# A change to a kernel

A Trainium2 kernel in raw Bass. Each change is traced through the code before it is run; then its result is given, and at the end why.

## The kernel

This version passes the check below. Lines that stand in the diff are not repeated here, as marked.

~~~python
from contextlib import ExitStack
import concourse.bass as bass
from concourse import mybir
ALU = mybir.AluOpType
ACT = mybir.ActivationFunctionType
F32 = mybir.dt.float32
P = 128
# ... lines 8 to 31 stand in the diff
    R = xprojT.shape[1]
    DR = dtprojT.shape[0]
    NS = (R - DR) // 2
    DC = per_channel.shape[2] - NS - 3
    RANK = factors.shape[0]
    ET = DI // P
    TT = L // P
    KT = DM // P
# ... lines 40 to 55 stand in the diff
        def sem(name):
            return ctx.enter_context(nc.semaphore(name))
        ident = sb("ident", [P, P])
        w_in = sb("w_in", [P, KT, DI])
        w_xp = sb("w_xp", [P, ET, R])
        w_dt = sb("w_dt", [DR, DI])
        chan = sb("chan", [P, ET, DC + 3 + NS])
        taps = chan[:, :, 0:DC]
        b_conv, b_dt, skip = (chan[:, :, DC + i] for i in range(3))
        a_log = chan[:, :, DC + 3:]
        a_neg = sb("a_neg", [P, ET, NS])
        bias_row = sb("bias_row", [P, DI])
        eps = sb("eps", [P, 1])
        w_ffn = sb("w_ffn", [P, ET, DI])
        xin = sb("xin", [P, 2, ET, L])
# ... lines 71 to 77 stand in the diff
        c_row = sb("c_row", [P, NS, L])
        stats = sb("stats", [P, ET, 6])
        mv = sb("mv", [P, ET, 2])
        rstd = sb("rstd", [P, ET])
        lnv = sb("lnv", [P, ET])
        nmr = sb("nmr", [P, ET])
        bx_t = sb("bx_t", [P, 2, TT, DI])
# ... lines 85 to 96 stand in the diff
        c_dram = nc.dram_tensor("c_scratch", [NB, NS, L], F32, kind="Internal").ap()
        w_proj_in = sem("w_proj_in")
        w_small_in = sem("w_small_in")
        ctx_in = sem("ctx_in")
# ... lines 101 to 107 stand in the diff
        a_exp = sem("a_exp")
        a_ready = sem("a_ready")
        projected = sem("projected")
        tap_now = sem("tap_now")
        tap_past = sem("tap_past")
        u_ready = sem("u_ready")
        z_stats = sem("z_stats")
        z_mv = sem("z_mv")
        z_ln = sem("z_ln")
        z_rstd = sem("z_rstd")
        z_nmr = sem("z_nmr")
        zs_ready = sem("zs_ready")
        xp_done = sem("xp_done")
        xd_ready = sem("xd_ready")
# ... lines 122 to 127 stand in the diff
        delta_ready = sem("delta_ready")
        du_ready = sem("du_ready")
        dut_done = sem("dut_done")
        dut_ready = sem("dut_ready")
        bank_free = [sem(f"bank_free{i}") for i in range(2)]
# ... lines 133 to 139 stand in the diff
        y_skip = sem("y_skip")
        y_gated = sem("y_gated")
        yt_done = sem("yt_done")
        x1_ready = sem("x1_ready")
        x1_stats = sem("x1_stats")
        x1_mv = sem("x1_mv")
        x1_ln = sem("x1_ln")
        x1_rstd = sem("x1_rstd")
        x1_biased = sem("x1_biased")
        h_ready = sem("h_ready")
        ht_done = sem("ht_done")
        ht_ready = sem("ht_ready")
        ffn_done = sem("ffn_done")
        out_ready = sem("out_ready")
        block = ctx.enter_context(nc.Block())
# ... lines 155 to 161 stand in the diff
            sp.dma_start(w_xp[:], xprojT.rearrange("(k p) r -> p k r", p=P)).then_inc(w_proj_in, 16)
            sp.dma_start(w_dt[:], dtprojT).then_inc(w_proj_in, 16)
            sp.dma_start(bias_row[:], ffn_bias.rearrange("(o e) -> o e", o=1).broadcast_to([P, DI])).then_inc(
                w_small_in, 16)
            for r in range(RANK):
                if r >= 2:
                    sp.wait_ge(f_added, r - 1)
                sp.dma_start(prod[:, 4 * (r % 2):4 * (r % 2) + 4],
                             factors[r].rearrange("(k p) e -> p k e", p=P)).then_inc(f_in[r % 2], 16)
            def load_c(b):
# ... lines 172 to 201 stand in the diff
            for r in range(1, RANK):
                if r == 1:
                    pool.wait_ge(f_in[0], 16)
                pool.wait_ge(f_in[r % 2], 16 * (r // 2 + 1))
                first = prod[:, 0:4] if r == 1 else w_ffn[:]
                if r > 1:
                    pool.wait_ge(f_added, r)
# ... lines 209 to 245 stand in the diff
                k = ET * b + e
                act.wait_ge(projected, k + 1)
                if e == 0 and b:
# ... lines 249 to 279 stand in the diff
                    nc.scalar.copy(bt[:, b % 2], spare[q % 2][:, 0:TT * R].rearrange("p (j r) -> p j r", r=R)
                                   ).then_inc(bt_ready, 1)
# ... lines 282 to 293 stand in the diff
                    nc.scalar.copy(du_t[:, b % 2, :, j * P:(j + 1) * P],
# ... lines 295 to 308 stand in the diff
                    q = use[kind, b, j]
                    if k >= 2:
                        act.wait_ge(ffn_done, k - 1)
                    nc.scalar.copy(h_t[:, j % 2], spare[q % 2][:].rearrange("p (k t) -> p k t", t=P)).then_inc(
# ... lines 313 to 357 stand in the diff
                dve.wait_ge(x_in, 16 * (b + 1))
                if b:
                    dve.wait_ge(zs_ready, ET * b)
                for e in range(ET):
                    nc.vector.bn_stats(stats[:, e], xin[:, b % 2, e]).then_inc(z_stats, 1)
                for e in range(ET):
                    dve.wait_ge(z_stats, ET * b + e + 1)
                    nc.vector.bn_aggr(mv[:, e], stats[:, e]).then_inc(z_mv, 1)
            def z_shift(b):
                dve.wait_ge(z_rstd, b + 1)
                dve.wait_ge(z_mv, ET * (b + 1))
                nc.vector.scalar_tensor_tensor(out=nmr[:], in0=mv[:, :, 0], scalar=-1.0, in1=rstd[:], op0=ALU.mult,
                                               op1=ALU.mult).then_inc(z_nmr, 1)
            def conv(b, pair):
                for s in range(1, DC):
                    for e in pair:
                        k = ET * b + e
                        if s == 1:
                            dve.wait_ge(tap_now, k + 1)
                        else:
                            dve.wait_ge(tap_past, (DC - 1) * (ET * b + pair[0]) + 2 * (s - 2) + (e - pair[0]) + 1)
                        q = use["conv", b, e]
                        last = nc.vector.scalar_tensor_tensor(
                            out=work[:, e, s:], in0=spare[q % 2][:, :L - s], scalar=taps[:, e, DC - 1 - s:DC - s],
                            in1=work[:, e, s:], op0=ALU.mult, op1=ALU.add).then_inc(tap_past, 1)
                dve.wait_ge(tap_past, (DC - 1) * (ET * b + pair[-1] + 1))
                for e in pair:
# ... lines 385 to 397 stand in the diff
                    if b:
                        dve.wait_ge(c_stored, 16 * b)
                        dve.wait_ge(dt_done, ET * b)
                        dve.wait_ge(bt_done, b)
                    nc.vector.tensor_copy(xdbl[:], spare[q % 2][0:R, :]).then_inc(xd_ready, 1)
                    dve.wait_ge(xd_ready, b + 1)
                    dve.sem_inc(bank_free[q % 2], 1)
                elif kind == "dt":
                    q = use[kind, b, j]
# ... lines 407 to 442 stand in the diff
                    dve.wait_ge(ffn_done, k + 1)
                    dve.wait_ge(x1_biased, k + 1)
                    nc.vector.scalar_tensor_tensor(out=xin[:, b % 2, j], in0=spare[q % 2][:], scalar=FFN_SCALE,
                                                   in1=xin[:, b % 2, j], op0=ALU.mult, op1=ALU.add).then_inc(
# ... lines 447 to 498 stand in the diff
                if q >= 2:
                    pe.wait_ge(bank_free[q % 2], q // 2)
                if kind == "conv":
# ... lines 502 to 508 stand in the diff
                    for e in range(ET):
                        pe.wait_ge(u_ready, ET * b + e + 1)
                        last = nc.tensor.matmul(bank[0:R, :], w_xp[:, e], u[:, b % 2, e], start=(e == 0),
                                                stop=(e == ET - 1))
                    last.then_inc(xp_done, 1)
                elif kind == "bt":
                    pe.wait_ge(xd_ready, b + 1)
                    for t in range(TT):
                        last = nc.tensor.transpose(bank[:, t * R:(t + 1) * R], xdbl[:, t * P:(t + 1) * P],
                                                   ident[0:R, 0:R])
                    last.then_inc(bt_done, 1)
                elif kind == "dt":
                    pe.wait_ge(xd_ready, b + 1)
                    nc.tensor.matmul(bank[:], w_dt[:, j * P:(j + 1) * P], xdbl[0:DR, :], start=True,
                                     stop=True).then_inc(dt_done, 1)
                elif kind == "dut":
                    pe.wait_ge(du_ready, k + 1)
                    for t in range(TT):
                        last = nc.tensor.transpose(bank[:, t * P:(t + 1) * P], work[:, j, t * P:(t + 1) * P], ident[:])
                    last.then_inc(dut_done, 1)
                elif kind == "yt":
                    for e in range(ET):
                        pe.wait_ge(y_gated, ET * b + e + 1)
                        last = nc.tensor.transpose(bank[:, e * P:(e + 1) * P], u[:, b % 2, e, j * P:(j + 1) * P],
                                                   ident[:])
                    last.then_inc(yt_done, 1)
# ... lines 535 to 541 stand in the diff
                    pe.wait_ge(ht_ready, k + 1)
                    pe.wait_ge(f_added, RANK)
                    for c in range(ET):
# ... lines 545 to 588 stand in the diff
    import numpy as np
    import concourse.bacc as bacc
    from concourse.bass_utils import run_bass_kernel_spmd
    channels = np.concatenate([L0_xattn_conv_w, np.reshape(L0_xattn_conv_b, (-1, 1)),
                               np.reshape(L0_xattn_dt_proj_b, (-1, 1)), np.reshape(L0_xattn_D, (-1, 1)),
                               L0_xattn_A_log], axis=1)
    arrays = dict(
        x=np.ascontiguousarray(x),
        ctxT=np.ascontiguousarray(np.transpose(ctx_1024, (0, 2, 1))),
        winT=np.ascontiguousarray(np.transpose(L0_xattn_in_proj_w)),
        per_channel=np.ascontiguousarray(channels.reshape(-1, P, channels.shape[1]).transpose(1, 0, 2)),
        xprojT=np.ascontiguousarray(np.transpose(L0_xattn_x_proj_w)),
        dtprojT=np.ascontiguousarray(np.transpose(L0_xattn_dt_proj_w)),
        factors=np.ascontiguousarray(L0_ffn_factors),
        ffn_bias=np.ascontiguousarray(L0_ffn_bias),
        identity=np.eye(P, dtype=np.float32),
    )
    nc = bacc.Bacc("TRN2", target_bir_lowering=False, num_devices=1)
    args = [nc.dram_tensor(n, arrays[n].shape, mybir.dt.from_np(arrays[n].dtype), kind="ExternalInput").ap()
            for n in _INS]
    out = nc.dram_tensor("out", x.shape, F32, kind="ExternalOutput").ap()
    ssm_ffn_kernel(nc, *args, out)
    r = run_bass_kernel_spmd(nc, [arrays], core_ids=[0])
    return r.results[0]["out"]
~~~

## The check

Each version is built for the chip and then run in the instruction-level simulator with its race detector on. The run must end, and the outputs must be finite and agree with the reference within bounds. A version can fail by a data race, a semaphore race, a deadlock, NaN or inf, wrong values, a read of memory that it has not written, or a refusal by the build. The simulator fills memory that was never written with NaN and refuses most reads of bytes that still belong to an earlier tile. The race detector takes semaphore waits and drains, with what follows from them, as order. Queue order serves between TensorE's matmuls and transposes, except in the row-tile case below; on another engine it does not order a compute instruction's write after an earlier compute instruction's read, whatever the distance. It also counts as data races, when nothing orders them, two engines on one PSUM bank and 32-partition quadrant, reads included; two matmuls from different row tiles of one tiling mode into one bank and quadrant; and two Pool instructions in which different Q7 cores both read or both write the same 16 partitions, the cores being counted from each operand's start partition. A wait on an engine's compute instruction covers its earlier compute instructions. Most reads of SBUF or PSUM bytes last written under another tensor's name are refused, padding included.

## Change 1, to the kernel above

~~~diff
--- before.py
+++ after.py
@@ -8,24 +8,29 @@
 LN_EXP = "natural_log_exp_and_others"
 LN_EPS = 1e-5
 SOFTPLUS_LINEAR = 30.0
-def plan(batches, tiles, pairs):
-    def project(b, part):
-        if not 0 <= b < batches:
-            return []
-        if part == 0:
-            return [("conv", b, e) for e in range(tiles)]
-        return [("xproj", b, 0), ("bt", b, 0)] + [("dt", b, e) for e in range(tiles)] + [("dut", b, e) for e in range(tiles)]
-    def feed(b, half):
-        if not 0 <= b < batches:
-            return []
-        js = range(half * tiles // 2, (half + 1) * tiles // 2)
-        return [("yt", b, j) for j in js] + [("ht", b, j) for j in js] + [("ffn", b, j) for j in js]
-    steps = {-1: [[], project(0, 0) + project(0, 1)]}
-    for b in range(batches):
-        steps[b] = [[("gate", b - 1, e) for e in range(tiles)] if b else [],
-                    feed(b - 1, 0) + feed(b - 1, 1), project(b + 1, 0), project(b + 1, 1)]
-    steps[batches] = [[("gate", batches - 1, e) for e in range(tiles)], feed(batches - 1, 0) + feed(batches - 1, 1)]
-    return steps
+NEXT, OWN, LAST = 1, 0, -1
+OFFSET = dict(conv=NEXT, usilu=NEXT, xproj=NEXT, bt=NEXT, dt=NEXT, soft=NEXT, dut=NEXT,
+              zstat=OWN, zshift=OWN, gatesilu=OWN,
+              skip=LAST, gate=LAST, yt=LAST, rstd=LAST, norm=LAST, bias=LAST, ht=LAST, ffn=LAST)
+PE_POINTS = {0: [("conv", 0)], 1: [("conv", 1)], 5: [("yt", 0)], 6: [("yt", 1)], 7: [("yt", 2)], 8: [("yt", 3)],
+             9: [("conv", 2)], 10: [("conv", 3)], 13: [("ht", 0)], 14: [("ht", 1)], 15: [("ffn", 0)],
+             16: [("xproj", 0)], 17: [("ffn", 1)], 18: [("bt", 0)], 19: [("dt", 0)], 20: [("dt", 1)],
+             21: [("dt", 2)], 22: [("dt", 3)], 23: [("ht", 2)], 24: [("ht", 3)], 25: [("ffn", 2)],
+             26: [("ffn", 3)], 27: [("dut", 0)], 28: [("dut", 1)], 29: [("dut", 2)], 30: [("dut", 3)]}
+ACT_POINTS = {2: [("conv", 0), ("conv", 1)], 9: [("rstd", 0), ("rstd", 1)], 10: [("rstd", 2), ("rstd", 3)],
+              12: [("conv", 2), ("conv", 3)], 14: [("zshift", 0), ("usilu", 0), ("gatesilu", 0)], 15: [("ht", 0)],
+              16: [("ht", 1)], 20: [("bt", 0)], 21: [("dt", 0)], 22: [("dt", 1)], 23: [("dt", 2)], 24: [("dt", 3)],
+              25: [("ht", 2)], 26: [("ht", 3)], 28: [("dut", 0)], 29: [("dut", 1)], 30: [("dut", 2)],
+              31: [("dut", 3)]}
+DVE_POINTS = {1: [("skip", 0), ("skip", 1)], 2: [("skip", 2), ("skip", 3)], 3: [("conv", 0)],
+              4: [("gate", e) for e in range(4)], 5: [("zstat", 0)], 6: [("yt", 0)], 7: [("yt", 1)], 8: [("yt", 2)],
+              9: [("yt", 3)], 11: [("norm", 0), ("norm", 1)], 12: [("conv", 2)], 14: [("zshift", 0), ("norm", 2)],
+              15: [("norm", 3)], 16: [("ffn", 0)], 17: [("xproj", 0)], 18: [("ffn", 1)], 20: [("dt", 0)],
+              21: [("dt", 1)], 22: [("dt", 2)], 23: [("dt", 3), ("soft", 0)], 24: [("soft", 1)], 25: [("soft", 2)],
+              26: [("soft", 3), ("ffn", 2)], 27: [("ffn", 3)]}
+POOL_POINTS = {7: [("bias", 0)], 8: [("bias", 1)], 9: [("bias", 2)], 10: [("bias", 3)]}
+def stages_at(points, step, point, batches):
+    return [(kind, step + OFFSET[kind], j) for kind, j in points.get(point, ()) if 0 <= step + OFFSET[kind] < batches]
 def ssm_ffn_kernel(nc, x, ctxT, winT, per_channel, xprojT, dtprojT, factors, ffn_bias, identity, out):
     NB, L, DI = x.shape
     DM = ctxT.shape[1]
@@ -40,16 +45,19 @@
     FFN_SCALE = float(RANK) ** -0.5
     assert L == DI == 512 and NS % 4 == 0 and ET == TT == 4
     UB = NS * ET
-    PAIRS = NS // 2
-    SEGMENTS = [(0, 1), (1, 3), (3, 6), (6, 8)]
-    assert SEGMENTS[-1][1] == PAIRS
+    POINTS = UB // 2
+    GROUPS = 4
+    NG = NS // GROUPS
     SDBU = 2
-    SDA = 8
-    SST = 4
-    SPR = 8
-    steps = plan(NB, ET, PAIRS)
-    in_psum = [s for k in sorted(steps) for part in steps[k] for s in part if s[0] != "gate"]
-    use = {s: q for q, s in enumerate(in_psum)}
+    SDA = 2 * ET
+    SST = ET
+    SPR = 2 * ET
+    STEPS = range(-1, NB + 1)
+    use = {}
+    for b in STEPS:
+        for point in range(POINTS):
+            for s in stages_at(PE_POINTS, b, point, NB):
+                use[s] = len(use)
     with ExitStack() as ctx:
         def sb(name, shape):
             return ctx.enter_context(nc.sbuf_tensor(name, shape, F32))
@@ -71,7 +79,8 @@
         u = sb("u", [P, 2, ET, L])
         delta = sb("delta", [P, 2, ET, L])
         work = sb("work", [P, ET, L])
-        zs = sb("zs", [P, 2, ET, L])
+        ctx_t = sb("ctx_t", [P, KT, L])
+        zs = sb("zs", [P, ET, L])
         xdbl = sb("xdbl", [R, L])
         bt = sb("bt", [P, 2, TT, R])
         du_t = sb("du_t", [P, 2, TT, DI])
@@ -85,12 +94,12 @@
         decay = sb("decay", [P, SDA, L])
         state = sb("state", [P, SST, L])
         prod = sb("prod", [P, SPR, L])
-        h = sb("h", [P, 2, DI])
+        h = sb("h", [P, TT, DI])
         h_t = sb("h_t", [P, 2, ET, P])
-        stats2 = sb("stats2", [P, 2, 6])
-        mv2 = sb("mv2", [P, 2, 2])
-        lnv2 = sb("lnv2", [P, 2])
-        rstd2 = sb("rstd2", [P, 2])
+        stats2 = sb("stats2", [P, TT, 6])
+        mv2 = sb("mv2", [P, TT, 2])
+        lnv2 = sb("lnv2", [P, TT])
+        rstd2 = sb("rstd2", [P, TT])
         dbu = [ctx.enter_context(nc.psum_tensor(f"dbu{i}", [P, L], F32)) for i in range(SDBU)]
         acc = [ctx.enter_context(nc.psum_tensor(f"acc{i}", [P, L], F32)) for i in range(ET)]
         spare = [ctx.enter_context(nc.psum_tensor(f"spare{i}", [P, L], F32)) for i in range(2)]
@@ -101,7 +110,7 @@
         x_in = sem("x_in")
         f_in = [sem(f"f_in{i}") for i in range(2)]
         c_stored = sem("c_stored")
-        c_in = [sem(f"c_in{i}") for i in range(len(SEGMENTS))]
+        c_in = [sem(f"c_in{i}") for i in range(GROUPS)]
         stored = sem("stored")
         f_added = sem("f_added")
         eps_set = sem("eps_set")
@@ -122,6 +131,7 @@
         bt_done = sem("bt_done")
         bt_ready = sem("bt_ready")
         dt_done = sem("dt_done")
+        dt_biased = sem("dt_biased")
         dt_capped = sem("dt_capped")
         dt_exp = sem("dt_exp")
         dt_ln = sem("dt_ln")
@@ -133,7 +143,6 @@
         bx_ready = sem("bx_ready")
         decay_ready = sem("decay_ready")
         dbu_ready = sem("dbu_ready")
-        pool_turn = sem("pool_turn")
         scanned = sem("scanned")
         multiplied = sem("multiplied")
         summed = sem("summed")
@@ -155,7 +164,7 @@
         @block.sync
         def _(sp):
             sp.dma_start(w_in[:], winT.rearrange("(k p) e -> p k e", p=P)).then_inc(w_proj_in, 16)
-            sp.dma_start(zs[:, 0, 0:KT], ctxT[0].rearrange("(k p) t -> p k t", p=P)).then_inc(ctx_in, 16)
+            sp.dma_start(ctx_t[:], ctxT[0].rearrange("(k p) t -> p k t", p=P)).then_inc(ctx_in, 16)
             sp.dma_start(chan[:], per_channel).then_inc(w_small_in, 16)
             sp.dma_start(xin[:, 0], x[0].rearrange("(k p) t -> p k t", p=P)).then_inc(x_in, 16)
             sp.dma_start(ident[:], identity).then_inc(w_proj_in, 16)
@@ -172,30 +181,32 @@
                 sp.wait_ge(xd_ready, b + 1)
                 sp.dma_start(c_dram[b], xdbl[DR + NS:R, :]).then_inc(c_stored, 16)
                 sp.wait_ge(c_stored, 16 * (b + 1))
-                for g, (p0, p1) in enumerate(SEGMENTS):
+                for g in range(GROUPS):
+                    rows = slice(NG * g, NG * (g + 1))
                     if b:
-                        sp.wait_ge(multiplied, UB * (b - 1) + 2 * ET * p1)
-                    rows = slice(2 * p0, 2 * p1)
-                    sp.dma_start(c_row[:, rows], c_dram[b:b + 1, rows].broadcast_to([P, 2 * (p1 - p0), L])
-                                 ).then_inc(c_in[g], 16)
-            def store_out(b):
-                for j in range(TT):
+                        sp.wait_ge(multiplied, UB * (b - 1) + ET * NG * (g + 1))
+                    sp.dma_start(c_row[:, rows], c_dram[b:b + 1, rows].broadcast_to([P, NG, L])).then_inc(c_in[g], 16)
+            def load_x(b):
+                if b >= 2:
+                    sp.wait_ge(stored, 16 * TT * (b - 1))
+                sp.dma_start(xin[:, b % 2], x[b].rearrange("(k p) t -> p k t", p=P)).then_inc(x_in, 16)
+            def store_out(b, tiles):
+                for j in tiles:
                     sp.wait_ge(out_ready, TT * b + j + 1)
                     sp.dma_start(out[b, j * P:(j + 1) * P, :], xin[:, b % 2, j]).then_inc(stored, 16)
+            load_x(1)
             load_c(0)
             for b in range(NB):
                 if b + 1 < NB:
-                    if b:
-                        sp.wait_ge(y_gated, ET * b)
-                    sp.dma_start(zs[:, (b + 1) % 2, 0:KT], ctxT[b + 1].rearrange("(k p) t -> p k t", p=P)).then_inc(ctx_in, 16)
+                    sp.wait_ge(projected, ET * (b + 1))
+                    sp.dma_start(ctx_t[:], ctxT[b + 1].rearrange("(k p) t -> p k t", p=P)).then_inc(ctx_in, 16)
                 if b:
-                    store_out(b - 1)
+                    store_out(b - 1, range(TT))
+                    if b + 1 < NB:
+                        load_x(b + 1)
                 if b + 1 < NB:
-                    if b:
-                        sp.wait_ge(stored, 16 * TT * b)
-                    sp.dma_start(xin[:, (b + 1) % 2], x[b + 1].rearrange("(k p) t -> p k t", p=P)).then_inc(x_in, 16)
                     load_c(b + 1)
-            store_out(NB - 1)
+            store_out(NB - 1, range(TT))
             sp.wait_ge(stored, 16 * TT * NB)
         @block.gpsimd
         def _(pool):
@@ -209,37 +220,25 @@
                 nc.gpsimd.tensor_tensor(w_ffn[:], first, prod[:, 4 * (r % 2):4 * (r % 2) + 4], ALU.add).then_inc(
                     f_added, 2 if r == 1 else 1)
             pool.wait_ge(f_added, RANK)
-            def states(b, g, n, odd):
-                for e in range(ET):
-                    unit = UB * b + ET * n + e
-                    slot = 4 * odd + e
-                    pool.wait_ge(scanned, unit + 1)
-                    if not (isinstance(n, int) and b == 0 and n < 2):
-                        pool.wait_ge(summed, unit - SPR + 1)
-                    pool.wait_ge(c_in[g], 16 * (b + 1))
-                    pool.sem_inc(pool_turn, 1)
-                    nc.gpsimd.tensor_tensor(prod[:, slot], state[:, e], c_row[:, bass.ds(n, 1), :].rearrange(
-                        "p o t -> p (o t)"), ALU.mult).then_inc(multiplied, 1)
+            def unit(b, n, e):
+                k = UB * b + ET * n + e
+                if e == 0 and n % NG == 0:
+                    pool.wait_ge(c_in[n // NG], 16 * (b + 1))
+                pool.wait_ge(scanned, k + 1)
+                if k >= SPR:
+                    pool.wait_ge(summed, k - SPR + 1)
+                nc.gpsimd.tensor_tensor(prod[:, k % SPR], state[:, e], c_row[:, n], ALU.mult).then_inc(multiplied, 1)
             def stage(kind, b, j):
-                if kind == "yt":
+                if kind == "bias":
                     pool.wait_ge(x1_ready, TT * b + j + 1)
-                    nc.gpsimd.tensor_tensor(xin[:, b % 2, j], h[:, j % 2], bias_row[:], ALU.add).then_inc(x1_biased, 1)
-            for b in range(NB):
-                for g, (p0, p1) in enumerate(SEGMENTS):
-                    if g == 0:
-                        states(b, g, 0, 0)
-                        for s in steps[b][0]:
-                            stage(*s)
-                        states(b, g, 1, 1)
-                    else:
-                        with pool.Fori(p0, p1) as i:
-                            states(b, g, i * 2, 0)
-                            states(b, g, i * 2 + 1, 1)
-                    if g < 3:
-                        for s in steps[b][g + 1]:
-                            stage(*s)
-            for s in steps[NB][1]:
-                stage(*s)
+                    nc.gpsimd.tensor_tensor(xin[:, b % 2, j], h[:, j], bias_row[:], ALU.add).then_inc(x1_biased, 1)
+            for b in STEPS:
+                for point in range(POINTS):
+                    if 0 <= b < NB:
+                        for k in (2 * point, 2 * point + 1):
+                            unit(b, k // ET, k % ET)
+                    for s in stages_at(POOL_POINTS, b, point, NB):
+                        stage(*s)
         @block.scalar
         def _(act):
             def copy_conv(b, e):
@@ -249,31 +248,30 @@
                     act.wait_ge(dut_done, ET * b)
                 nc.scalar.activation(work[:, e], spare[use["conv", b, e] % 2][:], ACT.Copy,
                                      scale=taps[:, e, DC - 1:DC]).then_inc(tap_now, 1)
-            def silus(b):
-                nc.scalar.preload_act_table_set(LN_EXP)
-                act.wait_ge(z_mv, ET * (b + 1))
-                nc.scalar.activation(lnv[:], mv[:, :, 1], ACT.Ln, bias=eps[:, 0:1]).then_inc(z_ln, 1)
-                act.wait_ge(z_ln, b + 1)
-                nc.scalar.activation(rstd[:], lnv[:], ACT.Exp, scale=-0.5).then_inc(z_rstd, 1)
-                for e in range(ET):
-                    act.wait_ge(tap_past, (DC - 1) * (ET * b + (e | 1) + 1))
-                    if e == 0 and b >= 2:
-                        act.wait_ge(yt_done, TT * (b - 1))
-                    nc.scalar.activation(u[:, b % 2, e], work[:, e], ACT.Silu, bias=b_conv[:, e:e + 1]).then_inc(
-                        u_ready, 1)
-                act.wait_ge(z_nmr, b + 1)
-                act.wait_ge(projected, ET * (b + 1))
-                if b >= 2:
-                    act.wait_ge(y_gated, ET * (b - 1))
-                for e in range(ET):
-                    nc.scalar.activation(zs[:, b % 2, e], xin[:, b % 2, e], ACT.Silu, scale=rstd[:, e:e + 1],
-                                         bias=nmr[:, e:e + 1]).then_inc(zs_ready, 1)
             def stage(kind, b, j):
                 k = ET * b + j
                 if kind == "conv":
                     copy_conv(b, j)
-                    if j == ET - 1:
-                        silus(b)
+                elif kind == "zshift":
+                    act.wait_ge(z_mv, ET * (b + 1))
+                    nc.scalar.activation(lnv[:], mv[:, :, 1], ACT.Ln, bias=eps[:, 0:1]).then_inc(z_ln, 1)
+                    act.wait_ge(z_ln, b + 1)
+                    nc.scalar.activation(rstd[:], lnv[:], ACT.Exp, scale=-0.5).then_inc(z_rstd, 1)
+                elif kind == "usilu":
+                    for e in range(ET):
+                        act.wait_ge(tap_past, (DC - 1) * (ET * b + (e | 1) + 1))
+                        if e == 0 and b >= 2:
+                            act.wait_ge(yt_done, TT * (b - 1))
+                        nc.scalar.activation(u[:, b % 2, e], work[:, e], ACT.Silu, bias=b_conv[:, e:e + 1]).then_inc(
+                            u_ready, 1)
+                elif kind == "gatesilu":
+                    act.wait_ge(z_nmr, b + 1)
+                    if b:
+                        act.wait_ge(y_gated, ET * b)
+                    for e in range(ET):
+                        nc.scalar.activation(zs[:, e], xin[:, b % 2, e], ACT.Silu, scale=rstd[:, e:e + 1],
+                                             bias=nmr[:, e:e + 1]).then_inc(zs_ready, 1)
+                    nc.scalar.preload_act_table_set(LN_EXP)
                 elif kind == "bt":
                     act.wait_ge(bt_done, b + 1)
                     q = use[kind, b, j]
@@ -282,12 +280,10 @@
                     act.wait_ge(bt_ready, b + 1)
                     act.sem_inc(bank_free[q % 2], 1)
                 elif kind == "dt":
-                    if j == 0:
-                        nc.scalar.preload_act_table_set(LN_EXP)
                     act.wait_ge(dt_capped, k + 1)
-                    nc.scalar.activation(delta[:, b % 2, j], delta[:, b % 2, j], ACT.Exp).then_inc(dt_exp, 1)
+                    nc.scalar.activation(work[:, j], work[:, j], ACT.Exp).then_inc(dt_exp, 1)
                     act.wait_ge(dt_exp, k + 1)
-                    nc.scalar.activation(delta[:, b % 2, j], delta[:, b % 2, j], ACT.Ln, bias=1.0).then_inc(dt_ln, 1)
+                    nc.scalar.activation(work[:, j], work[:, j], ACT.Ln, bias=1.0).then_inc(dt_ln, 1)
                 elif kind == "dut":
                     act.wait_ge(dut_done, k + 1)
                     q = use[kind, b, j]
@@ -295,14 +291,14 @@
                                    spare[q % 2][:].rearrange("p (j c) -> p j c", c=P)).then_inc(dut_ready, 1)
                     act.wait_ge(dut_ready, k + 1)
                     act.sem_inc(bank_free[q % 2], 1)
-                elif kind == "yt":
+                elif kind == "rstd":
                     act.wait_ge(x1_mv, k + 1)
-                    nc.scalar.activation(lnv2[:, j % 2:j % 2 + 1], mv2[:, j % 2, 1:2], ACT.Ln, bias=eps[:, 0:1]
+                    nc.scalar.activation(lnv2[:, j:j + 1], mv2[:, j, 1:2], ACT.Ln, bias=eps[:, 0:1]
                                          ).then_inc(x1_ln, 1)
                     act.wait_ge(x1_ln, k + 1)
-                    if k >= 2:
-                        act.wait_ge(h_ready, k - 1)
-                    nc.scalar.activation(rstd2[:, j % 2:j % 2 + 1], lnv2[:, j % 2:j % 2 + 1], ACT.Exp, scale=-0.5
+                    if b:
+                        act.wait_ge(h_ready, k - TT + 1)
+                    nc.scalar.activation(rstd2[:, j:j + 1], lnv2[:, j:j + 1], ACT.Exp, scale=-0.5
                                          ).then_inc(x1_rstd, 1)
                 elif kind == "ht":
                     act.wait_ge(ht_done, k + 1)
@@ -313,45 +309,34 @@
                         ht_ready, 1)
                     act.wait_ge(ht_ready, k + 1)
                     act.sem_inc(bank_free[q % 2], 1)
-            def states(b, n, odd):
-                if not (isinstance(n, int) and b == 0 and n < 2):
-                    act.wait_ge(dbu_ready, UB * b + ET * (n - 1))
-                for j in range(TT):
-                    nc.scalar.activation(bx_t[:, odd, j], du_t[:, b % 2, j], ACT.Copy,
-                                         scale=bt[:, b % 2, j, bass.ds(n + DR, 1)]).then_inc(bx_ready, 1)
-                for e in range(ET):
-                    unit = UB * b + ET * n + e
-                    if not (isinstance(n, int) and b == 0 and n < 2):
-                        act.wait_ge(scanned, unit - SDA + 1)
-                    nc.scalar.activation(decay[:, 4 * odd + e], delta[:, b % 2, e], ACT.Exp,
-                                         scale=a_neg[:, e, bass.ds(n, 1)]).then_inc(decay_ready, 1)
+            def unit(b, n, e):
+                k = UB * b + ET * n + e
+                if e == 0:
+                    if UB * b + ET * n >= 2 * ET:
+                        act.wait_ge(dbu_ready, UB * b + ET * (n - 1))
+                    for j in range(TT):
+                        nc.scalar.activation(bx_t[:, n % 2, j], du_t[:, b % 2, j], ACT.Copy,
+                                             scale=bt[:, b % 2, j, DR + n:DR + n + 1]).then_inc(bx_ready, 1)
+                if k >= SDA:
+                    act.wait_ge(scanned, k - SDA + 1)
+                nc.scalar.activation(decay[:, k % SDA], delta[:, b % 2, e], ACT.Exp,
+                                     scale=a_neg[:, e, n:n + 1]).then_inc(decay_ready, 1)
             nc.scalar.preload_act_table_set(LN_EXP)
             act.wait_ge(w_small_in, 16 * 2)
             nc.scalar.activation(a_neg[:], a_log, ACT.Exp).then_inc(a_exp, 1)
             act.wait_ge(eps_set, 1)
-            for s in steps[-1][1]:
-                stage(*s)
-            act.wait_ge(a_ready, 1)
-            for b in range(NB):
-                act.wait_ge(delta_ready, ET * (b + 1))
-                act.wait_ge(dut_ready, ET * (b + 1))
-                act.wait_ge(bt_ready, b + 1)
-                for g, (p0, p1) in enumerate(SEGMENTS):
-                    nc.scalar.preload_act_table_set(LN_EXP)
-                    if g == 0:
-                        states(b, 0, 0)
-                        for s in steps[b][0]:
-                            stage(*s)
-                        states(b, 1, 1)
-                    else:
-                        with act.Fori(p0, p1) as i:
-                            states(b, i * 2, 0)
-                            states(b, i * 2 + 1, 1)
-                    if g < 3:
-                        for s in steps[b][g + 1]:
-                            stage(*s)
-            for s in steps[NB][1]:
-                stage(*s)
+            for b in STEPS:
+                if 0 <= b < NB:
+                    act.wait_ge(a_ready, 1)
+                    act.wait_ge(delta_ready, ET * (b + 1))
+                    act.wait_ge(dut_ready, ET * (b + 1))
+                    act.wait_ge(bt_ready, b + 1)
+                for point in range(POINTS):
+                    if 0 <= b < NB:
+                        for k in (2 * point, 2 * point + 1):
+                            unit(b, k // ET, k % ET)
+                    for s in stages_at(ACT_POINTS, b, point, NB):
+                        stage(*s)
         @block.vector
         def _(dve):
             def z_norm(b):
@@ -385,13 +370,12 @@
                     dve.sem_inc(bank_free[use["conv", b, e] % 2], 1)
             def stage(kind, b, j):
                 k = ET * b + j
-                if kind == "conv":
-                    if j == 0:
-                        z_norm(b)
-                    if j % 2:
-                        conv(b, (j - 1, j))
-                    if j == ET - 1:
-                        z_shift(b)
+                if kind == "zstat":
+                    z_norm(b)
+                elif kind == "conv":
+                    conv(b, (j, j + 1))
+                elif kind == "zshift":
+                    z_shift(b)
                 elif kind == "xproj":
                     q = use[kind, b, j]
                     dve.wait_ge(xp_done, b + 1)
@@ -407,36 +391,45 @@
                     dve.wait_ge(dt_done, k + 1)
                     if j == 0 and b >= 2:
                         dve.wait_ge(decay_ready, UB * (b - 1))
-                    nc.vector.tensor_scalar(delta[:, b % 2, j], spare[q % 2][:], b_dt[:, j:j + 1], SOFTPLUS_LINEAR,
-                                            ALU.add, ALU.min).then_inc(dt_capped, 1)
-                    if j:
-                        soft(b, j - 1)
-                    if j == ET - 1:
-                        soft(b, j)
-                elif kind == "gate":
+                    nc.vector.tensor_scalar(delta[:, b % 2, j], spare[q % 2][:], b_dt[:, j:j + 1], None,
+                                            ALU.add).then_inc(dt_biased, 1)
+                    dve.wait_ge(dt_biased, k + 1)
+                    dve.sem_inc(bank_free[q % 2], 1)
+                    nc.vector.tensor_scalar(work[:, j], delta[:, b % 2, j], SOFTPLUS_LINEAR, None,
+                                            ALU.min).then_inc(dt_capped, 1)
+                elif kind == "soft":
+                    dve.wait_ge(dt_ln, k + 1)
+                    nc.vector.tensor_tensor(delta[:, b % 2, j], delta[:, b % 2, j], work[:, j], ALU.max).then_inc(
+                        delta_ready, 1)
+                    dve.wait_ge(delta_ready, k + 1)
+                    nc.vector.tensor_tensor(work[:, j], delta[:, b % 2, j], u[:, b % 2, j], ALU.mult).then_inc(
+                        du_ready, 1)
+                elif kind == "skip":
                     dve.wait_ge(summed, UB * (b + 1) - ET + j + 1)
                     nc.vector.scalar_tensor_tensor(out=u[:, b % 2, j], in0=u[:, b % 2, j], scalar=skip[:, j:j + 1],
                                                    in1=acc[j][:], op0=ALU.mult, op1=ALU.add).then_inc(y_skip, 1)
+                elif kind == "gate":
                     dve.wait_ge(y_skip, k + 1)
                     dve.wait_ge(zs_ready, ET * (b + 1))
-                    nc.vector.tensor_tensor(u[:, b % 2, j], u[:, b % 2, j], zs[:, b % 2, j], ALU.mult).then_inc(y_gated, 1)
+                    nc.vector.tensor_tensor(u[:, b % 2, j], u[:, b % 2, j], zs[:, j], ALU.mult).then_inc(y_gated, 1)
                 elif kind == "yt":
                     q = use[kind, b, j]
                     dve.wait_ge(yt_done, k + 1)
-                    if k >= 2:
-                        dve.wait_ge(ht_done, k - 1)
-                    nc.vector.tensor_tensor(h[:, j % 2], xin[:, b % 2, j], spare[q % 2][:], ALU.add).then_inc(
+                    if b:
+                        dve.wait_ge(ht_done, k - TT + 1)
+                    nc.vector.tensor_tensor(h[:, j], xin[:, b % 2, j], spare[q % 2][:], ALU.add).then_inc(
                         x1_ready, 1)
                     dve.wait_ge(x1_ready, k + 1)
                     dve.sem_inc(bank_free[q % 2], 1)
-                    nc.vector.bn_stats(stats2[:, j % 2], h[:, j % 2]).then_inc(x1_stats, 1)
+                    nc.vector.bn_stats(stats2[:, j], h[:, j]).then_inc(x1_stats, 1)
                     dve.wait_ge(x1_stats, k + 1)
-                    if k >= 2:
-                        dve.wait_ge(x1_ln, k - 1)
-                    nc.vector.bn_aggr(mv2[:, j % 2], stats2[:, j % 2]).then_inc(x1_mv, 1)
+                    if b:
+                        dve.wait_ge(x1_ln, k - TT + 1)
+                    nc.vector.bn_aggr(mv2[:, j], stats2[:, j]).then_inc(x1_mv, 1)
+                elif kind == "norm":
                     dve.wait_ge(x1_rstd, k + 1)
                     dve.wait_ge(x1_biased, k + 1)
-                    nc.vector.tensor_scalar(h[:, j % 2], h[:, j % 2], mv2[:, j % 2, 0:1], rstd2[:, j % 2:j % 2 + 1],
+                    nc.vector.tensor_scalar(h[:, j], h[:, j], mv2[:, j, 0:1], rstd2[:, j:j + 1],
                                             ALU.subtract, ALU.mult).then_inc(h_ready, 1)
                 elif kind == "ffn":
                     q = use[kind, b, j]
@@ -447,52 +440,28 @@
                                                        out_ready, 1)
                     dve.wait_ge(out_ready, k + 1)
                     dve.sem_inc(bank_free[q % 2], 1)
-            def soft(b, j):
-                k = ET * b + j
-                q = use["dt", b, j]
-                dve.wait_ge(dt_ln, k + 1)
-                nc.vector.scalar_tensor_tensor(out=delta[:, b % 2, j], in0=spare[q % 2][:], scalar=b_dt[:, j:j + 1],
-                                               in1=delta[:, b % 2, j], op0=ALU.add, op1=ALU.max).then_inc(
-                                                   delta_ready, 1)
-                dve.wait_ge(delta_ready, k + 1)
-                dve.sem_inc(bank_free[q % 2], 1)
-                nc.vector.tensor_tensor(work[:, j], delta[:, b % 2, j], u[:, b % 2, j], ALU.mult).then_inc(du_ready, 1)
-            def states(b, n, odd):
-                for e in range(ET):
-                    unit = UB * b + ET * n + e
-                    dve.wait_ge(decay_ready, unit + 1)
-                    dve.wait_ge(dbu_ready, unit + 1)
-                    if not (isinstance(n, int) and b == 0 and n == 0):
-                        dve.wait_ge(multiplied, unit - SST + 1)
-                    nc.vector.tensor_tensor_scan(state[:, e], decay[:, 4 * odd + e], dbu[e % SDBU][:], 0.0, ALU.mult,
-                                                 ALU.add).then_inc(scanned, 1)
+            def unit(b, n, e):
+                k = UB * b + ET * n + e
+                dve.wait_ge(decay_ready, k + 1)
+                dve.wait_ge(dbu_ready, k + 1)
+                if k >= SST:
+                    dve.wait_ge(multiplied, k - SST + 1)
+                nc.vector.tensor_tensor_scan(state[:, e], decay[:, k % SDA], dbu[k % SDBU][:], 0.0, ALU.mult,
+                                             ALU.add).then_inc(scanned, 1)
             nc.vector.memset(eps[:], LN_EPS).then_inc(eps_set, 1)
             dve.wait_ge(w_small_in, 16 * 2)
             dve.wait_ge(a_exp, 1)
             nc.vector.tensor_scalar(a_neg[:], a_neg[:], -1.0, None, ALU.mult).then_inc(a_ready, 1)
-            for s in steps[-1][1]:
-                stage(*s)
-            for b in range(NB):
-                for g, (p0, p1) in enumerate(SEGMENTS):
-                    if g == 0:
-                        states(b, 0, 0)
-                        for s in steps[b][0]:
-                            stage(*s)
-                        states(b, 1, 1)
-                    else:
-                        with dve.Fori(p0, p1) as i:
-                            states(b, i * 2, 0)
-                            states(b, i * 2 + 1, 1)
-                    if g < 3:
-                        for s in steps[b][g + 1]:
-                            stage(*s)
-            for s in steps[NB][0] + steps[NB][1]:
-                stage(*s)
+            for b in STEPS:
+                for point in range(POINTS):
+                    if 0 <= b < NB:
+                        for k in (2 * point, 2 * point + 1):
+                            unit(b, k // ET, k % ET)
+                    for s in stages_at(DVE_POINTS, b, point, NB):
+                        stage(*s)
         @block.tensor
         def _(pe):
             def stage(kind, b, j):
-                if kind == "gate":
-                    return
                 k = ET * b + j
                 q = use[kind, b, j]
                 bank = spare[q % 2]
@@ -502,7 +471,7 @@
                     if j == 0:
                         pe.wait_ge(ctx_in, 16 * (b + 1))
                     for c in range(KT):
-                        last = nc.tensor.matmul(bank[:], w_in[:, c, j * P:(j + 1) * P], zs[:, b % 2, c], start=(c == 0),
+                        last = nc.tensor.matmul(bank[:], w_in[:, c, j * P:(j + 1) * P], ctx_t[:, c], start=(c == 0),
                                                 stop=(c == KT - 1))
                     last.then_inc(projected, 1)
                 elif kind == "xproj":
@@ -535,7 +504,7 @@
                 elif kind == "ht":
                     pe.wait_ge(h_ready, k + 1)
                     for c in range(ET):
-                        last = nc.tensor.transpose(bank[:, c * P:(c + 1) * P], h[:, j % 2, c * P:(c + 1) * P],
+                        last = nc.tensor.transpose(bank[:, c * P:(c + 1) * P], h[:, j, c * P:(c + 1) * P],
                                                    ident[:])
                     last.then_inc(ht_done, 1)
                 elif kind == "ffn":
@@ -545,44 +514,38 @@
                         last = nc.tensor.matmul(bank[:], h_t[:, j % 2, c], w_ffn[:, c], start=(c == 0),
                                                 stop=(c == ET - 1))
                     last.then_inc(ffn_done, 1)
-            def states(b, n, odd, first=False, sums=True):
-                for e in range(ET):
-                    unit = UB * b + ET * n + e
-                    if e == 0:
-                        pe.wait_ge(bx_ready, UB * b + TT * (n + 1))
-                    if not (isinstance(n, int) and b == 0 and n == 0 and e < SDBU):
-                        pe.wait_ge(scanned, unit - SDBU + 1)
-                    for t in range(TT):
-                        last = nc.tensor.transpose(dbu[e % SDBU][:, t * P:(t + 1) * P],
-                                                   bx_t[:, odd, t, e * P:(e + 1) * P], ident[:])
-                    last.then_inc(dbu_ready, 1)
-                    if sums:
-                        add(b, n - 1, 1 - odd, e, start=first)
-            def add(b, n, odd, e, start=False, stop=False):
-                pe.wait_ge(multiplied, UB * b + ET * n + e + 1)
-                if start and b:
+            def unit(b, n, e):
+                k = UB * b + ET * n + e
+                if e == 0:
+                    pe.wait_ge(bx_ready, UB * b + TT * (n + 1))
+                if k >= SDBU:
+                    pe.wait_ge(scanned, k - SDBU + 1)
+                for t in range(TT):
+                    last = nc.tensor.transpose(dbu[k % SDBU][:, t * P:(t + 1) * P],
+                                               bx_t[:, n % 2, t, e * P:(e + 1) * P], ident[:])
+                last.then_inc(dbu_ready, 1)
+            def add(b, n, e):
+                k = UB * b + ET * n + e
+                pe.wait_ge(multiplied, k + 1)
+                if n == 0 and b:
                     pe.wait_ge(y_skip, ET * (b - 1) + e + 1)
-                nc.tensor.matmul(acc[e][:], ident[:], prod[:, 4 * odd + e], start=start, stop=stop).then_inc(summed, 1)
+                nc.tensor.matmul(acc[e][:], ident[:], prod[:, k % SPR], start=(n == 0),
+                                 stop=(n == NS - 1)).then_inc(summed, 1)
             pe.wait_ge(w_proj_in, 16 * 4)
-            for s in steps[-1][1]:
-                stage(*s)
-            for b in range(NB):
-                for g, (p0, p1) in enumerate(SEGMENTS):
-                    if g == 0:
-                        states(b, 0, 0, sums=False)
-                        states(b, 1, 1, first=True)
-                    else:
-                        with pe.Fori(p0, p1) as i:
-                            states(b, i * 2, 0)
-                            states(b, i * 2 + 1, 1)
-                    if g == 3:
-                        for e in range(ET):
-                            add(b, NS - 1, 1, e, stop=True)
-                    if g < 3:
-                        for s in steps[b][g + 1]:
-                            stage(*s)
-            for s in steps[NB][1]:
-                stage(*s)
+            for b in STEPS:
+                if b == NB:
+                    for e in range(ET):
+                        add(NB - 1, NS - 1, e)
+                for point in range(POINTS):
+                    if 0 <= b < NB:
+                        for k in (2 * point, 2 * point + 1):
+                            unit(b, k // ET, k % ET)
+                            if k >= ET:
+                                add(b, k // ET - 1, k % ET)
+                            elif b:
+                                add(b - 1, NS - 1, k % ET)
+                    for s in stages_at(PE_POINTS, b, point, NB):
+                        stage(*s)
 _INS = ["x", "ctxT", "winT", "per_channel", "xprojT", "dtprojT", "factors", "ffn_bias", "identity"]
 def kernel(x, ctx_1024, L0_xattn_in_proj_w, L0_xattn_conv_w, L0_xattn_conv_b, L0_xattn_x_proj_w, L0_xattn_dt_proj_w,
            L0_xattn_dt_proj_b, L0_xattn_A_log, L0_xattn_D, L0_ffn_factors, L0_ffn_bias):
~~~

### Trace

1. The diff in order.
 - `plan` becomes point tables (`PE_POINTS` and the others) with `OFFSET`; `use` is recounted from PE order.
 - `SEGMENTS`/`Fori` become 32 unrolled points of two units.
 - SBUF: `ctx_t` is added, `zs` becomes single, and `h`, `stats2`, `mv2`, `lnv2`, `rstd2` go to four slots.
 - Semaphores: `dt_biased` is new, `pool_turn` is gone, `c_in` has four entries.
 - SP: ctx goes to `ctx_t`; `load_x(1)` comes before `load_c(0)`; `load_x(b + 1)` follows `store_out(b - 1)`.
 - Pool: `unit`, plus `bias`.
 - ACT: `silus` is split into `zshift`, `usilu`, `gatesilu`; softplus runs in `work`; `rstd` is a stage.
 - DVE: `zstat` is separate from `conv`; `skip`, `gate`, `soft`, `norm` are separate.
 - PE: `unit` and `add`, with the last group's adds carried into the next batch.

2. Space. The old `SEGMENTS[-1][1] == PAIRS` gives NS = 16, so UB = 64 and POINTS = 32. Growth in bytes is 4096 (`h`) + 80 (statistics) + 2048·KT − 8192. KT is not printed. Buffers other than `w_in`, `w_xp`, `bt` and `chan` came to 203780 bytes before. With R = 48 and DC = 4 they reach 206452, plus 2048·KT. At KT = 2 this is 210548 before and 210628 after, against about 208 KiB. At KT = 4 the earlier version would itself exceed that. KT = 2 fits; the true value is not shown.

3. Can the unit chain deadlock? PE unit k needs `scanned >= k - 1`, and its add needs unit k−4 multiplied. DVE unit k needs decay k, dbu k and multiplied k−4. Pool needs `summed` for k−8; ACT needs `scanned` for k−8. At k = 0, 1 nothing is awaited on the rings; k = 8 needs scanned 1, summed 1; k = 63 needs scanned 62. Each wait points backwards, so the units alone run. A PE stage at point p may then wait on a DVE or ACT stage at a point up to p.

4. Spare banks in a middle step, PE point against the freeing point:
 - `conv0` at 0 and `conv1` at 1 need the previous step's `dut2`, `dut3`, freed by ACT 30 and 31.
 - `yt0` at 5 and `yt1` at 6 need DVE 3. `yt2` at 7 needs DVE 6, `yt3` at 8 needs DVE 7.
 - `conv2` at 9 needs DVE 8, `conv3` at 10 needs DVE 9. `ht0`, `ht1` at 13 and 14 need DVE 12.
 - `ffn0` at 15 needs ACT 15, `xproj` at 16 needs ACT 16, `ffn1` at 17 needs DVE 16, `bt` at 18 needs DVE 17.
 - `dt0` at 19 needs DVE 18; `dt1` at 20 needs ACT 20; `dt2`, `dt3` need DVE 20, 21; `ht2`, `ht3` need DVE 22, 23.
 - `ffn2`, `ffn3` at 25 and 26 need ACT 25, 26. `dut0`, `dut1` need DVE 26, 27; `dut2`, `dut3` need ACT 28, 29.
 None looks forward. Steps −1 and 0 have 14 uses each, an even number, and pair some uses differently, again never forward.

5. Other cross-engine stages. `skip 0, 1` at DVE 1 need adds made at PE point 0; `skip 2, 3` at 2 need PE point 1. `add(b, 0, 0)` at PE point 2 waits `y_skip` from DVE 1. `norm 0` at 11 needs `rstd` at ACT 9 and `bias` at Pool 7. `zshift` at DVE 14 needs ACT 14, which needs `z_mv` from DVE 5. No cycle appears. At `b == NB` the last four adds precede the stages, before `skip` needs them.

6. Is `zs`, now single, overwritten early? `gatesilu(b)` waits `y_gated >= ET * b`, which covers every gate of batch b−1. Closed. For `ctx_t`, `projected >= ET * (b + 1)` covers every earlier matmul reading it.

7. Softplus in `work`. Its old contents were read by `usilu`. DVE's write at `dt` follows `xp_done`, and the PE waited all four `u_ready` before that. `dt_biased` is awaited before `delta` is read back and before the bank is freed. `soft` reads after `dt_ln`. `conv` of the next batch waits `dut_done`. Ordered.

8. `c_row`: group g of batch b is reloaded at `multiplied >= 64(b-1) + 16(g+1)`, exactly after its last reader. Each `c_in[g]` has one DMA in flight. `stored` is awaited only at the full total then issued.

9. Is `x_in` still safe? Its increments are `sp.dma_start(xin[:, 0], x[0]...)`, 16, and `load_x(b)`, 16 each. Its waiter is `dve.wait_ge(x_in, 16 * (b + 1))` in `z_norm`. Batch 0 waits for 16.
 `load_x(1)` skips its only wait because of `if b >= 2`. Between the x[0] DMA and it, SP has more DMAs and the `f_added` waits. `f_added` is raised by Pool from `f_in` loads and says nothing about x[0]. Nothing on SP waits for x[0] or for `z_norm(0)`.
 `zstat` has offset OWN, so `z_norm(0)` runs at step 0, point 5, well after `load_x(1)` may be issued. Both DMAs can be in flight on one semaphore, with a waiter wanting only half of their total.

10. Does the shared SP queue order them? The Trainium skill's DMA page says completion is not FIFO per issuing engine, and that with two DMAs in flight on one semaphore the wait can pass on the later one's increments before the earlier has landed. So `x_in >= 16` can be met by, say, 10 from x[0] and 6 from x[1]. `bn_stats(stats[:, e], xin[:, 0, e])` would then read unfinished data.

11. Did another wait once close this? Before, x[1] was issued after `load_c(0)`, whose `sp.wait_ge(xd_ready, 1)` follows DVE's `xproj(0)`. `z_norm(0)` had run ahead of that in `conv` at j == 0. That chain put the 16-wait before the second increments. Both halves are gone: the load moved before `load_c(0)`, and `z_norm` moved after `xproj(0)`.

12. Later trips: `load_x(b + 1)` waits `stored` for batch b−1. That follows `ffn(b-1)` at DVE points 16 to 27 of step b, after `z_norm(b)` waited at point 5. x[2] is thus issued after the wait for 32. Only the first pair is exposed, but it is present on every run.

13. Weighing. Bank order, unit chain and buffer reuse close on the lines quoted; space has a small unseen margin. The unordered increments on `x_in` do not depend on timing to be detectable: no chain orders x[1]'s increments with the wait for 16. The unordered read of `xin[:, 0]` is a consequence of that same wait. The forecast is a semaphore race on `x_in`.

Verdict before the run: it fails with a semaphore race (chance of passing: 7 in 100).

### Result

The version passed the check.

## Why change 1 passed

A near version deadlocked:

~~~text
DeadlockException: Deadlock detected!
simulate(): machine quiescent with 9 timeline(s) still parked — deadlock:
  Core 0: ACT waits for PE, PE waits for ACT.
  Core 0: ACT is stuck at I-1406 (Activation, kernel.py:266): yt_done (Sem149) is 2 and must be >= 4. PE I-4962 (Matmult, kernel.py:508) would add 1, but comes 137 instructions after I-4771, where PE is stuck; 13 more instructions would add to it.
  Core 0: PE is stuck at I-4771 (EventSemaphore, just before kernel.py:531): bx_ready (Sem141) is 88 and must be >= 92. ACT I-1425 (Activation, kernel.py:319) would add 1, but comes 12 instructions after I-1406, where ACT is stuck; 167 more instructions would add to it.
[cut]
~~~

From that version to this one (the hunks that bear on the fault; one other is left out):

~~~diff
--- before.py
+++ after.py
@@ -13,22 +13,21 @@
               zstat=OWN, zshift=OWN, gatesilu=OWN,
               skip=LAST, gate=LAST, yt=LAST, rstd=LAST, norm=LAST, bias=LAST, ht=LAST, ffn=LAST)
-PE_POINTS = {0: [("conv", 0)], 1: [("conv", 1)], 5: [("conv", 2)], 6: [("conv", 3)], 9: [("yt", 0)],
-             10: [("yt", 1)], 12: [("xproj", 0)], 14: [("bt", 0)], 15: [("dt", 0)], 16: [("dt", 1)],
-             17: [("dt", 2)], 18: [("dt", 3)], 19: [("ht", 0)], 20: [("ht", 1)], 21: [("yt", 2)],
-             22: [("yt", 3)], 23: [("ffn", 0)], 24: [("ffn", 1)], 25: [("dut", 0)], 26: [("dut", 1)],
-             27: [("ht", 2)], 28: [("ht", 3)], 29: [("dut", 2)], 30: [("dut", 3)], 31: [("ffn", 2), ("ffn", 3)]}
-ACT_POINTS = {2: [("conv", 0), ("conv", 1)], 8: [("conv", 2), ("conv", 3)],
-              10: [("zshift", 0), ("usilu", 0), ("gatesilu", 0)], 13: [("rstd", 0), ("rstd", 1)],
-              16: [("bt", 0)], 18: [("dt", 0)], 19: [("dt", 1)], 20: [("dt", 2)], 21: [("dt", 3), ("ht", 0)],
-              22: [("ht", 1)], 24: [("rstd", 2)], 25: [("rstd", 3)], 27: [("dut", 0)], 28: [("dut", 1)],
-              29: [("ht", 2)], 30: [("ht", 3), ("dut", 2)], 31: [("dut", 3)]}
+PE_POINTS = {0: [("conv", 0)], 1: [("conv", 1)], 5: [("yt", 0)], 6: [("yt", 1)], 7: [("yt", 2)], 8: [("yt", 3)],
+             9: [("conv", 2)], 10: [("conv", 3)], 13: [("ht", 0)], 14: [("ht", 1)], 15: [("ffn", 0)],
+             16: [("xproj", 0)], 17: [("ffn", 1)], 18: [("bt", 0)], 19: [("dt", 0)], 20: [("dt", 1)],
+             21: [("dt", 2)], 22: [("dt", 3)], 23: [("ht", 2)], 24: [("ht", 3)], 25: [("ffn", 2)],
+             26: [("ffn", 3)], 27: [("dut", 0)], 28: [("dut", 1)], 29: [("dut", 2)], 30: [("dut", 3)]}
+ACT_POINTS = {2: [("conv", 0), ("conv", 1)], 9: [("rstd", 0), ("rstd", 1)], 10: [("rstd", 2), ("rstd", 3)],
+              12: [("conv", 2), ("conv", 3)], 14: [("zshift", 0), ("usilu", 0), ("gatesilu", 0)], 15: [("ht", 0)],
+              16: [("ht", 1)], 20: [("bt", 0)], 21: [("dt", 0)], 22: [("dt", 1)], 23: [("dt", 2)], 24: [("dt", 3)],
+              25: [("ht", 2)], 26: [("ht", 3)], 28: [("dut", 0)], 29: [("dut", 1)], 30: [("dut", 2)],
+              31: [("dut", 3)]}
 DVE_POINTS = {1: [("skip", 0), ("skip", 1)], 2: [("skip", 2), ("skip", 3)], 3: [("conv", 0)],
-              4: [("gate", e) for e in range(4)], 5: [("zstat", 0)], 8: [("conv", 2)], 10: [("zshift", 0), ("yt", 0)],
-              11: [("yt", 1)], 13: [("xproj", 0)], 14: [("norm", 0)], 15: [("norm", 1)], 16: [("dt", 0)],
-              17: [("dt", 1)], 18: [("dt", 2)], 19: [("dt", 3), ("soft", 0)], 20: [("soft", 1)], 21: [("soft", 2)],
-              22: [("yt", 2), ("soft", 3)], 23: [("yt", 3)], 24: [("ffn", 0)], 25: [("ffn", 1)], 26: [("norm", 2)],
-              27: [("norm", 3)]}
-DVE_NEXT_POINTS = [("ffn", 2), ("ffn", 3)]
-POOL_POINTS = {12: [("bias", 0)], 13: [("bias", 1)], 24: [("bias", 2)], 25: [("bias", 3)]}
+              4: [("gate", e) for e in range(4)], 5: [("zstat", 0)], 6: [("yt", 0)], 7: [("yt", 1)], 8: [("yt", 2)],
+              9: [("yt", 3)], 11: [("norm", 0), ("norm", 1)], 12: [("conv", 2)], 14: [("zshift", 0), ("norm", 2)],
+              15: [("norm", 3)], 16: [("ffn", 0)], 17: [("xproj", 0)], 18: [("ffn", 1)], 20: [("dt", 0)],
+              21: [("dt", 1)], 22: [("dt", 2)], 23: [("dt", 3), ("soft", 0)], 24: [("soft", 1)], 25: [("soft", 2)],
+              26: [("soft", 3), ("ffn", 2)], 27: [("ffn", 3)]}
+POOL_POINTS = {7: [("bias", 0)], 8: [("bias", 1)], 9: [("bias", 2)], 10: [("bias", 3)]}
 def stages_at(points, step, point, batches):
     return [(kind, step + OFFSET[kind], j) for kind, j in points.get(point, ()) if 0 <= step + OFFSET[kind] < batches]
@@ -96,10 +95,10 @@
         state = sb("state", [P, SST, L])
         prod = sb("prod", [P, SPR, L])
-        h = sb("h", [P, 2, DI])
+        h = sb("h", [P, TT, DI])
         h_t = sb("h_t", [P, 2, ET, P])
-        stats2 = sb("stats2", [P, 2, 6])
-        mv2 = sb("mv2", [P, 2, 2])
-        lnv2 = sb("lnv2", [P, 2])
-        rstd2 = sb("rstd2", [P, 2])
+        stats2 = sb("stats2", [P, TT, 6])
+        mv2 = sb("mv2", [P, TT, 2])
+        lnv2 = sb("lnv2", [P, TT])
+        rstd2 = sb("rstd2", [P, TT])
         dbu = [ctx.enter_context(nc.psum_tensor(f"dbu{i}", [P, L], F32)) for i in range(SDBU)]
         acc = [ctx.enter_context(nc.psum_tensor(f"acc{i}", [P, L], F32)) for i in range(ET)]
@@ -233,5 +232,5 @@
                 if kind == "bias":
                     pool.wait_ge(x1_ready, TT * b + j + 1)
-                    nc.gpsimd.tensor_tensor(xin[:, b % 2, j], h[:, j % 2], bias_row[:], ALU.add).then_inc(x1_biased, 1)
+                    nc.gpsimd.tensor_tensor(xin[:, b % 2, j], h[:, j], bias_row[:], ALU.add).then_inc(x1_biased, 1)
             for b in STEPS:
                 for point in range(POINTS):
@@ -295,10 +294,10 @@
                 elif kind == "rstd":
                     act.wait_ge(x1_mv, k + 1)
-                    nc.scalar.activation(lnv2[:, j % 2:j % 2 + 1], mv2[:, j % 2, 1:2], ACT.Ln, bias=eps[:, 0:1]
+                    nc.scalar.activation(lnv2[:, j:j + 1], mv2[:, j, 1:2], ACT.Ln, bias=eps[:, 0:1]
                                          ).then_inc(x1_ln, 1)
                     act.wait_ge(x1_ln, k + 1)
-                    if k >= 2:
-                        act.wait_ge(h_ready, k - 1)
-                    nc.scalar.activation(rstd2[:, j % 2:j % 2 + 1], lnv2[:, j % 2:j % 2 + 1], ACT.Exp, scale=-0.5
+                    if b:
+                        act.wait_ge(h_ready, k - TT + 1)
+                    nc.scalar.activation(rstd2[:, j:j + 1], lnv2[:, j:j + 1], ACT.Exp, scale=-0.5
                                          ).then_inc(x1_rstd, 1)
                 elif kind == "ht":
@@ -417,19 +416,19 @@
                     q = use[kind, b, j]
                     dve.wait_ge(yt_done, k + 1)
-                    if k >= 2:
-                        dve.wait_ge(ht_done, k - 1)
-                    nc.vector.tensor_tensor(h[:, j % 2], xin[:, b % 2, j], spare[q % 2][:], ALU.add).then_inc(
+                    if b:
+                        dve.wait_ge(ht_done, k - TT + 1)
+                    nc.vector.tensor_tensor(h[:, j], xin[:, b % 2, j], spare[q % 2][:], ALU.add).then_inc(
                         x1_ready, 1)
                     dve.wait_ge(x1_ready, k + 1)
                     dve.sem_inc(bank_free[q % 2], 1)
-                    nc.vector.bn_stats(stats2[:, j % 2], h[:, j % 2]).then_inc(x1_stats, 1)
+                    nc.vector.bn_stats(stats2[:, j], h[:, j]).then_inc(x1_stats, 1)
                     dve.wait_ge(x1_stats, k + 1)
-                    if k >= 2:
-                        dve.wait_ge(x1_ln, k - 1)
-                    nc.vector.bn_aggr(mv2[:, j % 2], stats2[:, j % 2]).then_inc(x1_mv, 1)
+                    if b:
+                        dve.wait_ge(x1_ln, k - TT + 1)
+                    nc.vector.bn_aggr(mv2[:, j], stats2[:, j]).then_inc(x1_mv, 1)
                 elif kind == "norm":
                     dve.wait_ge(x1_rstd, k + 1)
                     dve.wait_ge(x1_biased, k + 1)
-                    nc.vector.tensor_scalar(h[:, j % 2], h[:, j % 2], mv2[:, j % 2, 0:1], rstd2[:, j % 2:j % 2 + 1],
+                    nc.vector.tensor_scalar(h[:, j], h[:, j], mv2[:, j, 0:1], rstd2[:, j:j + 1],
                                             ALU.subtract, ALU.mult).then_inc(h_ready, 1)
                 elif kind == "ffn":
@@ -512,5 +505,5 @@
                     pe.wait_ge(h_ready, k + 1)
                     for c in range(ET):
-                        last = nc.tensor.transpose(bank[:, c * P:(c + 1) * P], h[:, j % 2, c * P:(c + 1) * P],
+                        last = nc.tensor.transpose(bank[:, c * P:(c + 1) * P], h[:, j, c * P:(c + 1) * P],
                                                    ident[:])
                     last.then_inc(ht_done, 1)
~~~

The riskiest place is `u`'s two-slot reuse. In `usilu`, batch 2 overwrites batch 0's slot, so ACT runs `act.wait_ge(yt_done, TT * (b - 1))`, that is 4.

In the near version `usilu` stood at ACT point 10, while PE had `yt` 2 and 3 at points 21 and 22. The message shows this cycle: `yt_done` is 2, and PE waits for `bx_ready` 92 = 64 + 4·7, the start of state n = 6 at point 12. ACT had issued up to n = 5 (88) and would raise it only after the stuck Silu.

Now `PE_POINTS` puts `yt` 0 to 3 at 5 to 8 and `usilu` at ACT 14, so PE needs nothing from ACT beyond point 8 first.

Taking all four `yt` before any `ht`, and all four `rstd` before any `norm`, needs four slots of `h`, `mv2` and `rstd2`. With two, DVE's `ht_done >= k - 1` for `yt` 2 at point 8 would wait for `ht` 0 at PE 13. ACT's `h_ready >= k - 1` for `rstd` 2 at 10 would wait for `norm` 0 at DVE 11. Both would likely deadlock (not run). Now `if b:` with `k - TT + 1` asks only for the previous batch.

The deciding rule comes from the code: a wait must not need a stage placed behind work that waits for the waiter.

On a chip. No chip run of this version is shown, and a pass in the simulator leaves that open.

The trace in hindsight. Step 9 went wrong: "`f_added` is raised by Pool from `f_in` loads and says nothing about x[0]". The factor loads are issued on SP after x[0]. For r = 2, SP runs `sp.wait_ge(f_added, r - 1)`, and Pool raises `f_added` only after `f_in[0]` and `f_in[1]` reach 16.

Both x[0] and the factor tiles span 128 partitions, so each uses 16 engines. The Trainium skill's DMA page says a semaphore increment lands only after every earlier write from that SDMA engine, across queues. A full factor count therefore follows x[0]'s data and increments, before `load_x(1)`. This holds if RANK is at least 3, which the `r >= 2` branch suggests but no printed line fixes. It is the likely reason that no race was reported. Step 10 states the page's shared-semaphore rule correctly, but the rule needs both DMAs in flight, which step 9 wrongly allowed. Step 11 describes the lost chain correctly but does not look for this one, and "Only the first pair is exposed" in step 12 and the forecast in step 13 inherit the error.

Step 5 declared no cycle without visiting `usilu`'s `yt_done` wait, the place where the near version deadlocked.

To carry over. When stages are moved between fixed points, check every buffer-reuse wait against the point of its producer on the other engine. Before calling a shared DMA semaphore racy, follow later full-count waits for DMAs of the same queue on the same SDMA engines back to the issuer.
